# A change to a kernel

A Trainium2 kernel in raw Bass. Each change is traced through the code before it is run; then its result is given, and at the end why.

## The inputs

From the reference program:

~~~python
kernel_name = 'mk_early_fusion_d2_tok_img768_r4_841083'
~~~

The reference program's inputs, by name, type and shape:

~~~text
x: float32 [64, 3, 64, 64]
txt: float32 [64, 32, 192]
L0_tok_conv_w: float32 [192, 3, 16, 16]
L0_tok_conv_b: float32 [192]
L0_tok_pos_table: float32 [1024, 192]
L0_attn_ln1_w: float32 [192]
L0_attn_ln1_b: float32 [192]
L0_attn_ln2_w: float32 [192]
L0_attn_ln2_b: float32 [192]
L0_attn_decay: float32 [192]
L0_attn_first: float32 [192]
L0_attn_Wk_a: float32 [192, 192]
L0_attn_Wv_a: float32 [192, 192]
L0_attn_Wr_a: float32 [192, 192]
L0_attn_Wo_a: float32 [192, 192]
L0_attn_Wk_f: float32 [768, 192]
L0_attn_Wv_f: float32 [192, 768]
L0_attn_Wr_f: float32 [192, 192]
L0_ffn_w_fc: float32 [768, 192]
L0_ffn_b_fc: float32 [768]
L0_ffn_w_proj: float32 [192, 768]
L0_ffn_b_proj: float32 [192]
L0_ffn_alpha_e: float32 [3]
L0_ffn_alpha_r: float32 [3]
L1_attn_w_in: float32 [576, 192]
L1_attn_w_out: float32 [192, 192]
L1_ffn_router_w: float32 [8, 192]
L1_ffn_w1: float32 [8, 512, 192]
L1_ffn_w2: float32 [8, 192, 512]
~~~

## The kernel

This version passes the check below. Parts that the changes do not touch are left out, as marked.

~~~python
from contextlib import ExitStack
import numpy as np
import concourse.bass as bass
from concourse import mybir
F32 = mybir.dt.float32
BF16 = mybir.dt.bfloat16
U32 = mybir.dt.uint32
I32 = mybir.dt.int32
ALU = mybir.AluOpType
ACT = mybir.ActivationFunctionType
AX = mybir.AxisListType
RMAX = bass.bass_isa.ReduceOp.max
RADD = bass.bass_isa.ReduceOp.add
P = 128
B, T, C = 64, 48, 192
TP, TX = 16, 32
HC = C // 2
NG, GB = 8, 8
GT = GB * T
NT = 3 * NG
KC = 768 // P
HID = 768
HCH = HID // P
ROWS = GB + GB // 2
# ... lines 25 to 27 left out
NH, DH = 12, 16
MAGIC = 12582912.0
EMBEDS, RATIOS = (96, 144, 192), (2, 3, 4)
NE, ID = 8, 512
# ... lines 32 to 37 left out
NBLK = 2 * B * T // P + NE - 1
# ... lines 39 to 41 left out
NP = B // 2
PP = 112
# ... lines 44 to 52 left out
    def did(self, ins):
        self.n += 1
        ins.then_inc(self.sem, 1)
# ... lines 56 to 59 left out
        self.eng, self.sem, self.per, self.base, self.n = eng, sem, per, 0, 0
    def turn(self, i):
        assert self.n in (0, self.per)
        self.base, self.n = i * self.per, 0
    def did(self, ins):
        self.n += 1
        ins.then_inc(self.sem, 1)
# ... lines 67 to 75 left out
def program(nc, a, out, X_rows, Y_rows):
    ctx = ExitStack()
    with ctx:
        def sb(name, shape, dt=F32, scope=ctx):
            return scope.enter_context(nc.sbuf_tensor(name, shape, dt))
# ... lines 81 to 91 left out
        PS = ctx.enter_context(nc.psum_tensor("PS", [P, 8, 512], F32))
# ... lines 93 to 95 left out
        ident = sb("ident", [P, P])
        identb = sb("identb", [P, P], BF16)
        neghalf = sb("neghalf", [P, 16])
        SC = sb("SC", [P, 26])
# ... lines 100 to 106 left out
        LA = sb("LA", [P, LASIZE], F32, lower)
# ... lines 108 to 112 left out
        with EarlySems() as early:
# ... lines 114 to 119 left out
            attend(nc, straight, early, a, sem, sb, PS, SC, ident, identb, ones, Q, K, V, XT, MX, LA, wf, wout, Qi, KMX, CX)
        channel_norm(nc, straight, sem, sb, PS, SC, H, ident, identb, ones, neghalf, XT, CX, Qi, wout, LA)
        lower.close()
        moe = ExitStack()
        with moe:
# ... lines 125 to 127 left out
                      "to": sb("rows_to", [P, NBLK], U32, moe)}
            PR = sb("PR", [P, NT, NE], F32, moe)
# ... lines 130 to 133 left out
            route(nc, straight, passed, a, sem, sb, PS, H, ident, neghalf, W1, W2, PR, ONE, imp, blocks, X_rows)
            experts(nc, straight, passed, sem, sb, PS, ident, W1, W2, PR, ONE, imp, GK, blocks, X_rows, Y_rows, H, out)
def mix_and_expand(nc, straight, passed, a, sem, sb_, PS, H, ident, identb, ones, neghalf, win, wmax, SC, LAST, LA, Q, K, V,
                   XT, MX, wf):
    scope = ExitStack()
    with scope:
        def sb(name, shape, dt=F32):
            return sb_(name, shape, dt, scope)
        used = [0]
        def low(p, shape):
            n, o = int(np.prod(shape)), used[0]
            used[0] = o + n
            assert used[0] <= LASIZE
            v = LA[0:p, o:o + n]
            names = "abc"[0:len(shape)]
            return v if len(shape) == 1 else v.rearrange("p (%s) -> p %s" % (" ".join(names), " ".join(names)),
                                                         **dict(zip(names[1:], shape[1:])))
        px = low(P, [KC, P])
# ... lines 152 to 166 stand in the diff
        hmask = sb("hmask", [P, HCH, 9])
        gc = sb("gc", [P, 3, HCH])
        gp_ = sb("gp_", [P, HCH, 9])
        cut = sb("cut", [P, 1])
        bfc = sb("bfc", [P, HCH])
        bpr = sb("bpr", [P, C])
        Wf = low(P, [2 * ROWS, TS])
        hc = sb("hc", [P, 3, 3, C])
# ... lines 175 to 183 stand in the diff
        M = low(P, [1 + 2 * ROWS * TS])
        A = low(P, [1 + 2 * ROWS * TS])
        Bd = low(P, [1 + 2 * ROWS * TS])
        E1 = low(P, [2 * ROWS, TS])
        E2 = low(P, [2 * ROWS, TS])
# ... lines 189 to 192 left out
        YP = sb("YP", [P, ROWS, TP])
        YX = sb("YX", [P, ROWS, TX])
# ... lines 195 to 209 left out
        g0 = gl[:, :, :].rearrange("p m t -> p (m t)").rearrange("p (k n) -> p k n", k=3)
        MM = N1[:, 2, :, :]
        hg = cw[:, :, :].rearrange("p (e j) c -> p e j c", e=2)
        top = sb("top", [P, 4, NG])
        vp4 = sb("vp4", [P, NT])
        rs4 = sb("rs4", [P, NT])
# ... lines 216 to 221 stand in the diff
            return ps.rearrange("p k (j c) -> p (k j) c", c=256)[:, 0:3, 0:C]
        def flat(ap):
            return ap.rearrange("p r t -> p (r t)")
        def before(buf):
            v = buf[:, 1:1 + 2 * ROWS * TS].rearrange("p (r t) -> p r t", t=TS)
# ... lines 227 to 232 left out
            return px[:, :, :]
        def first_slot(g):
            return slot(DOWN if g == 1 else FIRST_TURN)
# ... lines 236 to 248 stand in the diff
        END, EARLY = NG - 1, NG - 2
        def opened(g):
            return (2, 0, 3) if g == END else (1, 2, 3)
        def ffn_slot(g):
            return 0 if g == END else 3
        def last_slot(g):
            return 0 if g else 2
        def value_rows(ps):
            return ps[0:HC].rearrange("p k (j c) -> p (k j) c", c=256)[:, :, 0:C]
        with nc.Block() as block:
            @block.sync
# ... lines 260 to 265 stand in the diff
                    load(hc[:, g % 3, 1:3, :], a["text"][g], "text%d" % (g % 3))
                patches(0)
                load(cw[:, :, :], a["conv_w"], "conv_w")
                text(0)
                patches(1)
                text(1)
                load(cb[:, :], a["conv_b"].to_broadcast([P, C]), "positions")
# ... lines 273 to 294 stand in the diff
                    row = h // 2 % 2 * (HC // 2) + h // 4 * DH
                    load(wf[h % 6 * DH:h % 6 * DH + DH, h // 6, :], a["w_out"][row:row + DH, h % 2, :], "wout_in")
                for g in range(2, NG):
                    sp.wait_ge(s["embedded"], g if g > 2 else 1)
# ... lines 299 to 303 left out
            def _(gp):
                def once(ins):
                    ins.then_inc(s["consts"], 1)
# ... lines 307 to 313 left out
                gp.wait_ge(s["consts"], 7)
# ... lines 315 to 337 left out
                def turn(i):
# ... lines 339 to 348 left out
                    if i + 1 < NG:
# ... lines 350 to 352 left out
                        gp.tensor_tensor(out=D1[:, 0, :, :], in0=EX[:, 0, :, :], in1=bf, op=ALU.mult
                                         ).then_inc(s["dpart"], 1)
                        gp.tensor_tensor(out=D1[:, 1, :, :], in0=EX[:, 1, :, :], in1=bb, op=ALU.mult
                                         ).then_inc(s["dpart"], 1)
                    if 0 <= i and i + 2 < NG:
                        first_inverses(i + 2)
                first_inverses(0)
                first_inverses(1)
                def last_inverses(n, r):
                    gp.wait_ge(s["var4s"], n)
                    gp.tensor_tensor(out=rs4[:, r], in0=vp4[:, r],
                                     in1=neghalf[:, 0:1].broadcast_to([P, r.stop - r.start]), op=ALU.pow
# ... lines 365 to 372 left out
                inverse(FFN, "var3", "rstd3", END)
                last_inverses(2, three(EARLY))
                last_inverses(3, three(END))
            @block.tensor
            def _(pe):
# ... lines 378 to 402 stand in the diff
                        pe.wait_ge(s["relu0"], (g - 2) * HCH + 2)
                    turn(hn, first_slot(g), "turned1")
                def keys_values_receptance(g):
# ... lines 406 to 435 stand in the diff
                    turn(hx, slot(ffn_slot(g)), "turned3")
# ... lines 437 to 455 stand in the diff
                        pe.wait_ge(s["w1_ready"], 3 * HCH)
                    if g == END:
                        pe.wait_ge(s["h2"], END)
                    for j in range(3):
                        for m in range(HCH):
# ... lines 461 to 464 left out
                def mix_turn(g):
                    pe.wait_ge(s["norm2"], g * 3 + 3)
                    turn(hx, slot(MIX_TURN), "turned2")
                def mix_up(g):
                    pe.wait_ge(s["hT2"], g * 2 + 2)
                    if g == 0:
# ... lines 471 to 483 stand in the diff
                    elif g == END:
# ... lines 485 to 494 stand in the diff
                    for j in range(3):
                        for m in range(HCH):
                            mm = pe.matmul(slot(DOWN)[:, j // 2, (j % 2) * 256:(j % 2) * 256 + C],
                                           kf[:, m, j * P:(j + 1) * P], wvf[:, m, :],
                                           start=m == 0, stop=m == HCH - 1)
                    mm.then_inc(s["down"], 1)
                def last_turn(g):
                    pe.wait_ge(s["norm4"], g * 3 + 3)
                    if g == 0:
                        pe.wait_ge(s["relu0"], EARLY * HCH + HCH)
                    elif g == 1:
                        pe.wait_ge(s["gelu"], END * HCH + 4)
# ... lines 507 to 513 left out
                def queries_keys(g, k):
                    pe.wait_ge(s["xg"], g * 4 + 4)
                    if g == 0 and k == 0:
                        pe.wait_ge(s["h1"], END)
# ... lines 518 to 526 left out
                def last_values(g):
                    if g == 0:
                        pe.wait_ge(s["gate"], END)
# ... lines 530 to 538 left out
                    mm.then_inc(s["v4"], 1)
                pe.wait_ge(s["conv_w"], 16)
                embed(0)
# ... lines 542 to 548 stand in the diff
                        pe.wait_ge(s["k_in"], (i + 2) * 2)
                        embed(i + 2)
                    if 1 <= i:
# ... lines 552 to 591 left out
            def _(act):
                def mirrored(g, w, ps, dst, got):
                    act.wait_ge(s["kvr"], g * 3 + w + 1)
                    act.activation(dst[:, 0:ROWS, 1:TS], rows(ps)[:, 0:ROWS, 0:T], ACT.Identity
                                   ).then_inc(s[got], 1)
                    act.activation(dst[:, ROWS:2 * ROWS, 1:TS], rows(ps)[:, 0:ROWS, T - 1::-1],
                                   ACT.Identity).then_inc(s[got], 1)
# ... lines 599 to 607 left out
                def receptance(g):
                    act.wait_ge(s["kvr"], g * 3 + 3)
# ... lines 610 to 614 left out
                def decays(g):
                    act.wait_ge(s["e1p"], g + 1)
                    for (src, _), (dst, k) in zip(halves(EV), halves(E1)):
                        act.activation(dst, src, ACT.Exp, bias=rate[:, 0, k:k + 1]).then_inc(s["e1"], 1)
# ... lines 619 to 626 left out
                def first_norms(g):
                    act.wait_ge(s["rstd1"], 4 * g + 4)
                    for j in range(3):
                        t = g * 3 + j
                        act.activation(hn[:, j, :], hc[:, g % 3, j, :], ACT.Identity, scale=rs0[:, t:t + 1],
                                       bias=nm0[:, t:t + 1]).then_inc(s["norm1"], 1)
                def first_inputs(g):
                    for j in range(3):
                        t = g * 3 + j
                        act.activation(x0[:, g % 2, j, :], hc[:, g % 3, j, :], ACT.Identity,
                                       scale=rs[:, FIRST, t:t + 1], bias=nm[:, FIRST, t:t + 1]).then_inc(s["x0"], 1)
                def first_turned(g):
                    act.wait_ge(s["turned1"], g + 1)
                    if g == 1:
                        act.wait_ge(s["kvr"], 3)
# ... lines 642 to 659 stand in the diff
                        act.activation(gl[:, m, :], slot(opened(g)[m // 2])[:, m % 2, 0:GT], ACT.Gelu_apprx_tanh,
                                       bias=bfc[:, m:m + 1]).then_inc(s["gelu"], 1)
                def relu_squared(g):
                    for m in range(HCH):
                        act.wait_ge(s["up"], g * HCH + m + 1)
                        act.activation(kf[:, m, :], slot(UP[m // 2])[:, m % 2, 0:GT], ACT.Relu
                                       ).then_inc(s["relu0"], 1)
                        act.wait_ge(s["relu0"], g * HCH + m + 1)
                        act.activation(kf[:, m, :], kf[:, m, :], ACT.Square).then_inc(s["relu"], 1)
                def gates(g):
                    act.wait_ge(s["gatemm"], g + 1)
                    act.activation(gate[:, :, :], tiles(slot(GATE)), ACT.Tanh, scale=0.5).then_inc(s["gate"], 1)
                def last_turned(g):
                    act.wait_ge(s["turned4"], g + 1)
                    for c in range(2):
                        for j0, j1, t0, t1 in ((0, P, 0, TP), (P, GT, TP, T)):
                            act.activation(XT[:, c, g * GT:(g + 1) * GT].rearrange("p (b t) -> p b t", t=T)[:, :, t0:t1],
                                           slot(last_slot(g))[0:HC, c, j0:j1].rearrange("p (b t) -> p b t", t=t1 - t0),
                                           ACT.Copy).then_inc(s["xg"], 1)
                def queries_keys_in(g, k):
                    if g == 0 and k == 0:
                        act.wait_ge(s["y"], NG * 2)
                    for h in range(2):
                        act.wait_ge(s["qk"], g * 4 + 2 * k + h + 1)
                        act.activation((Q, K)[k][:, h, g * GT:(g + 1) * GT], slot(QK_SLOTS[k])[0:HC, h, 0:GT], ACT.Copy,
                                       scale=wmax[0:HC, 2:3]).then_inc(s["qk_in"], 1)
                def last_values_in(g):
                    act.wait_ge(s["v4"], g + 1)
                    act.activation(V[:, g * 4:(g + 1) * 4, :], value_rows(slot(V4_SLOT)), ACT.Copy,
# ... lines 689 to 695 stand in the diff
                first_inputs(1)
                act.wait_ge(s["setup"], 1)
                for i in range(-1, END):
# ... lines 699 to 744 left out
            def _(v):
                st = straight.on(v)
                def one(ins):
                    st.did(ins)
                    st.settle()
# ... lines 750 to 758 left out
                def apply(n, g, src, rstd, ready):
                    v.wait_ge(s[rstd], g + 1)
                    for j in range(3):
                        t = g * 3 + j
                        v.tensor_scalar(hx[:, j, :], src[:, j, :], mean[:, n, t, 0:1], rs[:, n, t:t + 1],
                                        ALU.subtract, ALU.mult).then_inc(s[ready], 1)
# ... lines 765 to 770 left out
                def place(g):
                    v.wait_ge(s["text%d" % (g % 3)], g // 3 * 16 + 16)
                    v.wait_ge(s["embedded"], g + 1)
# ... lines 774 to 784 left out
                def finished(g):
                    v.wait_ge(s["turned2"], NG if g == EARLY else g + 1)
                    if g == END:
                        v.wait_ge(s["turned3"], END)
# ... lines 789 to 807 left out
                    v.tensor_tensor(EX[:, 0, :, :], mf, MM[:, :, :], ALU.subtract).then_inc(s["mm"], 1)
                    v.tensor_tensor(EX[:, 1, :, :], mb, MM[:, :, :], ALU.subtract).then_inc(s["mm"], 1)
# ... lines 810 to 812 left out
                def mixed(g):
# ... lines 814 to 818 left out
                    if g:
                        v.tensor_tensor(x2b[:, :, :], H[:, three(g - 1), :], bcast(bpr[:, :], 3, 1), ALU.add
                                        ).then_inc(s["x2b"], 1)
                        v.wait_ge(s["turned3"], EARLY if g == END else g)
# ... lines 823 to 833 left out
                def products(g):
                    af, ab = before(A)
# ... lines 836 to 869 left out
                def last_norm(g):
                    v.wait_ge(s["rstd4s"], max(1, g - EARLY + 2))
# ... lines 872 to 880 left out
                def largest(g, k):
                    v.wait_ge(s["qk_in"], g * 4 + 2 * k + 2)
                    st.did(v.tensor_reduce(top[0:HC, k, g:g + 1], (Q, K)[k][:, :, g * GT:(g + 1) * GT], AX.XY, ALU.max,
                                           apply_absolute_value=True))
                def largest_value(g):
                    v.wait_ge(s["v4_in"], g + 1)
# ... lines 887 to 893 stand in the diff
                    for j, r in enumerate(RATIOS):
                        for i, e in enumerate(EMBEDS):
                            st.did(v.tensor_scalar(g0[:, i, 0:r * e], g0[:, i, 0:r * e], aij[:, i, j:j + 1], None,
                                                   ALU.add))
                        st.settle()
                    one(v.tensor_tensor(gp_[:, :, :], hmask[:, :, :],
                                        bcast(aij[:, :, :].rearrange("p i j -> p (i j)"), HCH, 1), ALU.mult))
# ... lines 901 to 916 stand in the diff
                            v.tensor_scalar(w1[:, m, e0:e1], w1[:, m, e0:e1], gc[:, i, m:m + 1], None,
                                            ALU.mult).then_inc(s["w1_ready"], 1)
# ... lines 919 to 925 left out
                def project_largest():
# ... lines 927 to 929 left out
                    v.wait_ge(s["win_in"], 16)
# ... lines 931 to 941 left out
                st.did(v.memset(g0[:, :, :], 0.0))
                st.did(v.memset(top[:, :, :], 0.0))
                st.did(v.memset(MX[:, :], 0.0))
                v.wait_ge(s["positions"], 16 * (GB + 1))
# ... lines 946 to 951 stand in the diff
                    for d in range(2):
                        st.did(v.tensor_scalar(Wf[:, d * ROWS + r0:d * ROWS + r1, :],
                                               Wf[:, d * ROWS + r0:d * ROWS + r1, :], rate[:, 0, k:k + 1], None,
                                               ALU.add))
                st.settle()
                v.wait_ge(s["consts"], 12)
                one(v.memset(Wf[:, :, 0:1], 3 * NEG))
                v.sem_inc(s["setup"], 1)
# ... lines 960 to 987 left out
                v.wait_ge(s["embedded"], NG)
# ... lines 989 to 1015 left out
def attend(nc, straight, early, a, sem, sb_, PS, SC, ident, identb, ones, Q, K, V, XT, MX, LA, wf, wout, Qi, KMX, CX):
    scope = ExitStack()
    with scope:
        def sb(name, shape, dt=F32):
            return sb_(name, shape, dt, scope)
# ... lines 1021 to 1025 left out
        E = LA[:, 0:NS * SETW].rearrange("p (a n) -> p a n", a=NS)
        RS = sb("RS", [P, NS, 2 * NH])
        Vbd = sb("Vbd", [PP, B, C], BF16)
        low = sb("low", [P, NP * C // 2])
# ... lines 1030 to 1034 left out
        odd = sb("odd", [HC, 1])
# ... lines 1036 to 1047 left out
        def rows(n):
            return E[0:PP, n, :].rearrange("p (r n) -> p r n", n=T)
# ... lines 1050 to 1053 left out
        with nc.Block() as block:
# ... lines 1055 to 1072 left out
            def _(pe):
                def scores(turn):
# ... lines 1075 to 1083 left out
                    for slot in range(2):
                        for e in range(2):
                            b = 4 * n + 2 * slot + e
                            tok = slice(b * T, b * T + T)
# ... lines 1088 to 1095 left out
                def move(r):
# ... lines 1097 to 1100 left out
                    for e in range(2):
                        for o in range(2):
                            src = Vi[:, r, :].rearrange("p (k o n) -> p k o n", o=2, n=DH)[:, :, o, :]
                            dst = PS[0:PP, 6 + r % 2, e * C:(e + 1) * C].rearrange(
# ... lines 1105 to 1158 left out
            def _(act):
                def keys(i):
                    act.activation(K[:, :, chunk(i)], K[:, :, chunk(i)], ACT.Identity, scale=SC[0:HC, F_K:F_K + 1],
                                   bias=SC[0:HC, F_M:F_M + 1]).then_inc(s["k_magic"], 1)
                def odd_keys(i):
                    act.wait_ge(s["k_magic"], i + 1)
                    act.activation(KM[:, 1, :, chunk(i)], K[:, :, chunk(i)], ACT.Identity, scale=masks[:, 1:2],
                                   bias=odd[:, 0:1]).then_inc(s["k_odd"], 1)
                def moved(r):
                    act.wait_ge(s["moved"], r + 1)
                    act.activation(Vbd[:, 2 * r:2 * r + 2, :], PS[0:PP, 6 + r % 2, 0:2 * C].rearrange(
                        "p (e n) -> p e n", e=2), ACT.Copy).then_inc(s["vbd"], 1)
                def steps(n):
                    act.wait_ge(s["scores"], NS + n + 1)
                    act.activation(E[0:PP, n, :].rearrange("p (k n) -> p k n", k=3), score_banks(n), ACT.Identity,
                                   scale=SC[0:PP, F_SCORE:F_SCORE + 1], bias=SC[0:PP, F_M:F_M + 1]
# ... lines 1175 to 1187 left out
                def contexts(g):
                    act.wait_ge(s["used"], 2 * g + 2)
                    act.activation(CX[:, :, g * GT:(g + 1) * GT], context_banks(g), ACT.Copy).then_inc(s["cx"], 1)
# ... lines 1191 to 1217 left out
            def _(v):
                st = straight.on(v)
                def one(ins):
                    st.did(ins)
                    st.settle()
# ... lines 1223 to 1236 left out
                def over_partitions(k, src, dst, op):
                    v.tensor_scalar(diag[:, :], ident[:, :], src, None, ALU.mult).then_inc(s["diag"], 1)
                    v.wait_ge(s["spread"], k)
                    one(v.tensor_reduce(dst, PS[:, 7, 0:P], AX.X, op))
                def row_maxima(n):
# ... lines 1242 to 1244 left out
                    v.tensor_reduce(rm[0:PP, n % 4, :], rows(n), AX.X, ALU.max).then_inc(s["rowmax"], 1)
                def row_sums(n):
                    v.wait_ge(s["exp"], n + 1)
                    v.tensor_reduce(sums_of(n), rows(n), AX.X, ALU.add).then_inc(s["sums"], 1)
                def weights(n):
                    v.tensor_tensor(rows(n), rows(n), bcast(sums_of(n), T, 2), ALU.mult).then_inc(s["prod"], 1)
                def integers(n):
# ... lines 1252 to 1254 left out
                    dst = Ai[:, n % 2, :, :].rearrange("p k (o n) -> p k o n", o=2)[:, :, :, 0:T]
                    src = E[0:PP, n, :].rearrange("p (k o n) -> p k o n", o=2, n=T)
# ... lines 1257 to 1351 left out
def channel_norm(nc, straight, sem, sb_, PS, SC, H, ident, identb, ones, neghalf, XT, CX, cT, wout, LA):
    scope = ExitStack()
    with scope:
        def sb(name, shape, dt=F32):
            return sb_(name, shape, dt, scope)
# ... lines 1357 to 1359 left out
        Y = LA[0:HC, 0:2 * B * T].rearrange("p (c n) -> p c n", c=2)
# ... lines 1361 to 1367 left out
        def part(x, g):
            return x[:, :, g * GT:(g + 1) * GT]
        def banks(g):
            return PS[0:HC, 2 * (g % 3):2 * (g % 3) + 2, 0:GT]
        with nc.Block() as block:
# ... lines 1373 to 1403 left out
            def _(act):
                def context_magic(g):
                    act.activation(part(CX, g), part(CX, g), ACT.Identity, scale=SC[0:HC, F_CTX:F_CTX + 1],
                                   bias=SC[0:HC, F_M:F_M + 1]).then_inc(s["c_magic"], 1)
# ... lines 1408 to 1433 left out
            def _(v):
                st = straight.on(v)
                def one(ins):
                    st.did(ins)
                    st.settle()
# ... lines 1439 to 1500 left out
                def rounded(g):
                    v.wait_ge(s["rn_magic"], g + 1)
                    src = part(Y, g).rearrange("p c (b t) -> p c b t", t=T)
# ... lines 1504 to 1517 left out
def route(nc, straight, passed, a, sem, sb_, PS, H, ident, neghalf, W1, W2, PR, ONE, imp, blocks, X_rows):
    scope = ExitStack()
    with scope:
        def sb(name, shape, dt=F32):
            return sb_(name, shape, dt, scope)
# ... lines 1523 to 1545 left out
        t1 = sb("t9", [P, 6, NT])
        cand = sb("cand", [P, NT, NE])
        rest = sb("rest", [P, NT, NE])
# ... lines 1549 to 1552 left out
        slot = sb("slot", [P, 3, CHOICES])
# ... lines 1554 to 1556 left out
        A = sb("A9", [P, CHOICES, P], BF16)
# ... lines 1558 to 1562 left out
        with nc.Block() as block:
            @block.sync
            def _(sp):
                def load(dst, src):
                    sp.dma_start(dst, src).then_inc(s["weights"], 16)
# ... lines 1568 to 1635 left out
            def _(act):
                def apply(q):
                    act.wait_ge(s["shifted"], q + 1)
                    for t in range(q * QT, (q + 1) * QT):
                        act.activation(X[:, t, :], H[:, t, :], ACT.Identity, scale=rstd[:, t:t + 1],
                                       bias=shift[:, t:t + 1]).then_inc(s["applied"], 1)
# ... lines 1642 to 1659 left out
            def _(v):
                st = straight.on(v)
                def one(ins):
                    st.did(ins)
                    st.settle()
# ... lines 1665 to 1694 left out
                def choose(h):
# ... lines 1696 to 1704 left out
                    src = PR
# ... lines 1706 to 1774 left out
                st.did(v.tensor_tensor(blocks["to"][:, :], bt[:, 4, :], bt[:, 1, :], ALU.add))
# ... lines 1776 to 1805 left out
        def sb(name, shape, dt=F32):
            return sb_(name, shape, dt, scope)
# ... lines 1808 to 1814 left out
        hT = sb("hT10", [P, 2, ID])
        yb = sb("yb", [P, 2, C])
        yk = sb("yk", [P, 2, NT, C])
        def part(q):
            return slice(q * QT, (q + 1) * QT)
# ... lines 1820 to 1869 left out
                def up(b, par):
                    pe.wait_ge(s["xT"], b + 1)
                    pe.wait_ge(s["weights"], b + 1)
                    if not static(b) or b >= 2:
                        pe.wait_ge(s["silu"], b - 1)
                    def out(m):
                        return PS[:, 2 + 2 * par + m // 2, (m % 2) * P:(m % 2 + 1) * P]
                    for m in range(2):
                        for half in range(2):
                            k = 2 * half + m
                            pe.matmul(out(k), Wb[:, par, k * P:(k + 1) * P], xT[:, par, 1 - half, :],
                                      start=True, stop=False, skip_group_check=True)
                        for half in range(2):
                            r = slice(64 * half, 64 * half + 64)
                            mm = pe.matmul(out(2 * half + m), Wb[r, par, ID + m * P:ID + (m + 1) * P],
                                           xT[r, par, half, :], start=False, stop=True, skip_group_check=True)
                    mm.then_inc(s["up"], 1)
# ... lines 1887 to 1992 left out
    wo = i["L1_attn_w_out"].T.reshape(3, 2, 2, DH, C).transpose(2, 1, 0, 3, 4)
# ... lines 1994 to 2022 left out
    rows = [nc.dram_tensor(n, shape, F32, kind="Internal").ap()
            for n, shape in (("x_rows", (NE * ROOM, C + 1)), ("y_rows", (2 * B * T, C)))]
# ... lines 2025 to 2031 left out
~~~

## The check

Each version is built for the chip and then run in the instruction-level simulator with its race detector on. The run must end, and the outputs must be finite and agree with the reference within bounds. A version can fail by a data race, a semaphore race, a deadlock, NaN or inf, wrong values, a read of memory that it has not written, or a refusal by the build. The simulator fills memory that was never written with NaN and refuses most reads of bytes that still belong to an earlier tile.

## Change 1, to the kernel above

~~~diff
--- before.py
+++ after.py
@@ -152,15 +152,16 @@
         cw = sb("cw", [P, KC, C])
         pos = sb("pos", [P, C])
         cb = sb("cb", [P, C])
-        lnv = sb("lnv", [HC, 4, 2])
-        wkvr = low(HC, [2, 3 * C]).rearrange("p c (w n) -> p c w n", w=3)
+        lnv = sb("lnv", [P, 2, 4])
+        lnr = sb("lnr", [P, 2, 4, 2])
+        wkvr = low(P, [5, C])
         wo = sb("wo", [P, 2, C])
-        wkf = sb("wkf", [HC, 2, HID])
-        wrf = sb("wrf", [HC, 2, C])
+        wkf = sb("wkf", [P, HID + HID // 2])
+        wrf = sb("wrf", [P, 2, C])
         wvf = sb("wvf", [P, HCH, C])
         dec = sb("dec", [P, 2, 2])
         rate = sb("rate", [P, 2, 2])
-        w0 = sb("w0", [HC, 2, HID])
+        w0 = sb("w0", [P, HID + HID // 2])
         w1 = sb("w1", [P, HCH, C])
         alpha = sb("alpha", [P, 2, 3])
         aij = sb("aij", [P, 3, 3])
@@ -175,9 +176,9 @@
         x0 = sb("x0", [P, 2, 3, C])
         hn = sb("hn", [P, 3, C])
         hx = sb("hx1", [P, 3, C])
-        hT = low(HC, [2, GT])
-        hT2 = sb("hT2", [HC, 2, GT])
-        xf = sb("xf", [HC, 2, GT])
+        hT = low(P, [2, GT])
+        hT2 = sb("hT2", [P, 2, GT])
+        xf = sb("xf", [P, 2, GT])
         KK = low(P, [2 * ROWS, TS])
         VV = low(P, [2 * ROWS, TS])
         SR = low(P, [ROWS, T])
@@ -216,6 +217,12 @@
         FIRST, MIXED, FFN = 0, 1, 2
         def slot(k):
             return PS[:, 2 * k:2 * k + 2, :]
+        def rest(odd):
+            return slice(0, 64) if odd else slice(64, P)
+        def wide(w, odd):
+            return w[:, 0:HID].rearrange("p (k e n) -> p k e n", e=2, n=P)[:, :, odd, :]
+        def narrow(w, odd):
+            return w[rest(odd), HID:HID + HID // 2].rearrange("p (k n) -> p k n", n=P)
         def rows(ps):
             return ps.rearrange("p k (r t) -> p (k r) t", t=64)
         def tiles(ps):
@@ -236,13 +243,13 @@
         def embedding(g):
             return slot(DOWN if g == 1 else ATTN)[:, 1, 256:256 + C]
         s = {n: sem("p1_" + n) for n in (
-            "first", "second", "text0", "text1", "text2", "conv_w", "positions", "kvr_w", "mix_w", "alphas", "late", "win_in", "decfirst", "consts", "setup", "embedded",
+            "first", "second", "text0", "text1", "text2", "conv_w", "positions", "kvr_w", "ln_in", "lnv", "mix_w", "alphas", "late", "win_in", "decfirst", "consts", "setup", "embedded",
             "var1", "var2", "var3", "rstd1", "rstd2", "rstd3", "x0", "norm1", "norm2", "norm3",
             "turned1", "turned2", "turned3", "hT", "hT2", "xf", "kvr", "k_in", "v_in", "r_in", "m", "e1p", "d2",
             "e1", "e2", "ev", "mm", "ex", "b_scan", "a_scan", "dpart", "y", "attn", "x1", "xh", "up", "relu0",
             "relu", "gatemm", "gate", "down", "ff", "h1", "x2b", "upf", "gelu", "downf", "h2", "w0_ready", "w1_ready", "wmaxes",
             "wmax_all", "var4s", "rstd4s", "norm4", "turned4", "xg", "wout_in", "qk", "qk_in", "v4", "v4_in")}
-        NL = 6
+        NL = 14
         K_SLOT, V_SLOT, R_SLOT, ATTN, MIX_TURN, FIRST_TURN = 0, 1, 2, 0, 0, 2
         UP, GATE, DOWN, CLOSE = (2, 3, 0), 1, 3, 1
         QK_SLOTS, V4_SLOT = (3, 2), 1
@@ -260,6 +267,15 @@
             def _(sp):
                 def load(dst, src, ready):
                     sp.dma_start(dst, src).then_inc(s[ready], 16)
+                def split(dst, src, ready):
+                    def columns(odd):
+                        return src.rearrange("p c (k e n) -> p c k e n", e=2, n=P)[:, :, :, odd, :]
+                    load(wide(dst, 0)[0:HC], columns(0)[:, 0], ready)
+                    load(wide(dst, 0)[HC:P], columns(0)[0:P - HC, 1], ready)
+                    load(wide(dst, 1)[0:P - HC], columns(1)[64:HC, 0], ready)
+                    load(wide(dst, 1)[P - HC:P], columns(1)[:, 1], ready)
+                    load(narrow(dst, 0), columns(0)[P - HC:HC, 1], ready)
+                    load(narrow(dst, 1), columns(1)[0:64, 0], ready)
                 def patches(g):
                     load(patch(g), a["patches"][g], "second" if g == 1 else "first")
                 def text(g):
@@ -273,22 +289,33 @@
                 for k in range(GB):
                     load(pos[TP * k:TP * (k + 1), :], a["pos"], "positions")
                 load(dec[:, :, :], a["decfirst"], "decfirst")
-                load(lnv[:, :, :], a["ln"], "kvr_w")
-                load(wkvr[:, :, :, :], a["w_kvr"], "kvr_w")
+                for dst, src in ((lnr[0:HC, 0], a["ln"]), (lnr[HC:P, 0], a["ln"][0:P - HC]),
+                                 (lnr[0:P - HC, 1], a["ln"][64:HC]), (lnr[P - HC:P, 1], a["ln"])):
+                    load(dst, src, "ln_in")
+                for dst, src in ((wkvr[0:HC, 0:3:2, :], a["w_kvr"][:, 0, 0:3:2, :]),
+                                 (wkvr[HC:P, 0:3:2, :], a["w_kvr"][0:P - HC, 1, 0:3:2, :]),
+                                 (wkvr[0:P - HC, 1, :], a["w_kvr"][64:HC, 0, 1, :]),
+                                 (wkvr[P - HC:P, 1, :], a["w_kvr"][:, 1, 1, :]),
+                                 (wkvr[64:P, 3:5, :], a["w_kvr"][P - HC:HC, 1, 0:3:2, :]),
+                                 (wkvr[0:64, 3, :], a["w_kvr"][0:64, 0, 1, :])):
+                    load(dst, src, "kvr_w")
                 load(alpha[:, 0, :], a["alpha_e"].to_broadcast([P, 3]), "alphas")
                 load(alpha[:, 1, :], a["alpha_r"].to_broadcast([P, 3]), "alphas")
                 load(hmask[:, :, :], a["hmask"], "alphas")
-                load(cut[:, :], a["cut"], "alphas")
+                load(cut[P - HC:P, :], a["cut"][0:HC, :], "alphas")
+                load(cut[0:P - HC, :], a["cut"][0:P - HC, :], "alphas")
                 text(2)
                 load(wo[:, 0, :], a["Wo"][0:P, :], "mix_w")
                 load(wo[0:64, 1, :], a["Wo"][P:C, :], "mix_w")
                 load(wo[64:P, 1, :], a["Wo"][P:C, :], "mix_w")
-                load(wkf[:, :, :], a["Wk_f"], "mix_w")
+                split(wkf, a["Wk_f"], "mix_w")
                 load(bfc[:, :], a["b_fc"], "late")
                 load(bpr[:, :], a["b_proj"].to_broadcast([P, C]), "late")
-                load(wrf[:, :, :], a["Wr_f"], "late")
+                for dst, src in ((wrf[0:HC, 0, :], a["Wr_f"][:, 0, :]), (wrf[HC:P, 0, :], a["Wr_f"][0:P - HC, 1, :]),
+                                 (wrf[0:P - HC, 1, :], a["Wr_f"][64:HC, 0, :]), (wrf[P - HC:P, 1, :], a["Wr_f"][:, 1, :])):
+                    load(dst, src, "late")
                 load(wvf[:, :, :], a["Wv_f"], "late")
-                load(w0[:, :, :], a["w_fc"], "late")
+                split(w0, a["w_fc"], "late")
                 load(w1[:, :, :], a["w_proj"], "late")
                 load(win[:, :, :], a["w_in"], "win_in")
                 for h in range(NH):
@@ -378,25 +405,22 @@
                 def turn(src, dst, turned):
                     for c in range(2):
                         for j in range(3):
-                            mm = pe.transpose(dst[0:HC, c, j * P:(j + 1) * P], src[:, j, c * HC:(c + 1) * HC],
-                                              ident[:, :])
+                            mm = pe.transpose(dst[:, c, j * P:(j + 1) * P], src[:, j, c * 64:c * 64 + P], ident[:, :])
                     mm.then_inc(s[turned], 1)
+                def third(bank, w, x, k, done):
+                    for m in range(3 * k, 3 * k + 3):
+                        pe.matmul(bank(m), w[:, m * P:(m + 1) * P], x[:, m % 2, :],
+                                  start=True, stop=False, skip_group_check=True)
+                    for m in range(3 * k, 3 * k + 3):
+                        r = rest(m % 2)
+                        pe.matmul(bank(m), w[r, HID + m // 2 * P:HID + (m // 2 + 1) * P], x[r, 1 - m % 2, :],
+                                  start=False, stop=True, skip_group_check=True).then_inc(s[done], 1)
                 def embed(g):
                     pe.wait_ge(s["second" if g == 1 else "first"], 16 if g <= 1 else g * 16)
                     for k in range(KC):
                         mm = pe.matmul(embedding(g), patch(g)[:, k, :], cw[:, k, :],
                                        start=k == 0, stop=k == KC - 1, skip_group_check=True)
                     mm.then_inc(s["embedded"], 1)
-                def part(w, ps):
-                    r = rows(ps)
-                    for c in range(2):
-                        pe.matmul(r[:, 0:GB, 0:T], wkvr[:, c, w, 0:P], hT[:, c, :], start=c == 0, stop=c == 1)
-                    for half in range(2):
-                        tok = slice(half * GT // 2, (half + 1) * GT // 2)
-                        for c in range(2):
-                            mm = pe.matmul(r[64 * half:64 * half + 64, GB:ROWS, 0:T], wkvr[:, c, w, P:C],
-                                           hT[:, c, tok], start=c == 0, stop=c == 1)
-                    mm.then_inc(s["kvr"], 1)
                 def first_turn(g):
                     pe.wait_ge(s["norm1"], g * 3 + 3)
                     if 0 <= g - 2:
@@ -406,30 +430,46 @@
                     pe.wait_ge(s["hT"], g * 4 + 4)
                     if g >= 2:
                         pe.wait_ge(s["relu0"], (g - 1) * HCH)
-                    part(0, slot(K_SLOT))
-                    if g >= 2:
                         pe.wait_ge(s["gate"], g - 1)
-                    part(1, slot(V_SLOT))
-                    part(2, slot(R_SLOT))
+                    def up(w):
+                        return rows(slot((K_SLOT, V_SLOT, R_SLOT)[w]))[:, 0:GB, 0:T]
+                    def low(w, half):
+                        return rows(slot((K_SLOT, V_SLOT, R_SLOT)[w]))[64 * half:64 * half + 64, GB:ROWS, 0:T]
+                    def tokens(half):
+                        return slice(half * GT // 2, (half + 1) * GT // 2)
+                    for w in range(3):
+                        pe.matmul(up(w), wkvr[:, w, 0:P], hT[:, w % 2, :], start=True, stop=False, skip_group_check=True)
+                    for w in range(3):
+                        r = rest(w % 2)
+                        pe.matmul(up(w), wkvr[r, 3 + w // 2, 0:P], hT[r, 1 - w % 2, :],
+                                  start=False, stop=True, skip_group_check=True)
+                    for w in range(3):
+                        for half in range(2):
+                            pe.matmul(low(w, half), wkvr[:, w, P:C], hT[:, w % 2, tokens(half)],
+                                      start=True, stop=False, skip_group_check=True)
+                    for w in range(3):
+                        r = rest(w % 2)
+                        for half in range(2):
+                            mm = pe.matmul(low(w, half), wkvr[r, 3 + w // 2, P:C], hT[r, 1 - w % 2, tokens(half)],
+                                           start=False, stop=True, skip_group_check=True)
+                        mm.then_inc(s["kvr"], 1)
                 def attention(g):
                     pe.wait_ge(s["y"], g * 2 + 2)
                     if g == 0:
-                        pe.wait_ge(s["mix_w"], 64)
-                    for j, (Y, r0, nr) in enumerate(((YP, 0, 8), (YX, 0, 4), (YX, 4, 4))):
-                        Y = Y[:, :, :]
-                        up = Y[:, r0:r0 + nr, :].rearrange("p r t -> p (r t)")
-                        low = Y[:, GB:ROWS, :].rearrange("p r t -> p (r t)")
-                        o = slot(ATTN)[:, j // 2, (j % 2) * 256:(j % 2) * 256 + C]
-                        pe.matmul(o, up, wo[:, 0, :], start=True, stop=False,
+                        pe.wait_ge(s["mix_w"], 16 * 9)
+                    def to(j):
+                        return slot(ATTN)[:, j // 2, (j % 2) * 256:(j % 2) * 256 + C]
+                    def flow(Y, r0, r1):
+                        return Y[:, r0:r1, :].rearrange("p r t -> p (r t)")
+                    for j, (Y, r0, r1) in enumerate(((YP, 0, 8), (YX, 0, 4), (YX, 4, 8))):
+                        pe.matmul(to(j), flow(Y, r0, r1), wo[:, 0, :], start=j != 1, stop=False, skip_group_check=True)
+                    for j in (1, 2):
+                        r = slice(64 * (j - 1), 64 * j)
+                        pe.matmul(to(j), flow(YX, GB, ROWS)[r, :], wo[r, 1, :], start=False, stop=True,
                                   skip_group_check=True)
-                        if j == 0:
-                            for q in (0, 64):
-                                mm = pe.matmul(o[q:q + 64, :], low[q:q + 64, :], wo[q:q + 64, 1, :],
-                                               start=False, stop=True, skip_group_check=True)
-                        else:
-                            q = 64 * (j - 1)
-                            mm = pe.matmul(o, low[q:q + 64, :], wo[q:q + 64, 1, :],
-                                           start=False, stop=True, skip_group_check=True)
+                    for r in (slice(0, 64), slice(64, P)):
+                        mm = pe.matmul(to(0)[r, :], flow(YP, GB, ROWS)[r, :], wo[r, 1, :], start=False, stop=True,
+                                       skip_group_check=True)
                     mm.then_inc(s["attn"], 1)
                 def ffn_turn(g):
                     pe.wait_ge(s["norm3"], g * 3 + 3)
@@ -437,19 +477,16 @@
                 def ffn_up(g):
                     pe.wait_ge(s["xf"], g * 2 + 2)
                     if g == 0:
-                        pe.wait_ge(s["w0_ready"], 3)
+                        pe.wait_ge(s["w0_ready"], 5)
                     if g < EARLY:
                         pe.wait_ge(s["r_in"], g + 3)
                         pe.wait_ge(s["v_in"], (g + 3) * 2)
                     elif g == EARLY:
                         pe.wait_ge(s["gate"], NG)
-                    for m in range(HCH):
-                        if g == EARLY and m == 4:
+                    for k in range(2):
+                        if g == EARLY and k == 1:
                             pe.wait_ge(s["h1"], NG)
-                        for c in range(2):
-                            mm = pe.matmul(slot(opened(g)[m // 2])[:, m % 2, 0:GT], w0[:, c, m * P:(m + 1) * P],
-                                           xf[:, c, :], start=c == 0, stop=c == 1)
-                        mm.then_inc(s["upf"], 1)
+                        third(lambda m: slot(opened(g)[m // 2])[:, m % 2, 0:GT], w0, xf, k, "upf")
                 def ffn_down(g):
                     pe.wait_ge(s["gelu"], g * HCH + HCH)
                     if g == 0:
@@ -471,13 +508,10 @@
                         pe.wait_ge(s["r_in"], 2)
                     if g == END:
                         pe.wait_ge(s["qk_in"], 4)
-                    for m in range(HCH):
-                        if g == END and m == 2:
-                            pe.wait_ge(s["xf"], EARLY * 2 + 2)
-                        for c in range(2):
-                            mm = pe.matmul(slot(UP[m // 2])[:, m % 2, 0:GT], wkf[:, c, m * P:(m + 1) * P],
-                                           hT2[:, c, :], start=c == 0, stop=c == 1)
-                        mm.then_inc(s["up"], 1)
+                    if g == END:
+                        pe.wait_ge(s["xf"], EARLY * 2 + 2)
+                    for k in range(2):
+                        third(lambda m: slot(UP[m // 2])[:, m % 2, 0:GT], wkf, hT2, k, "up")
                     if g == 0:
                         pe.wait_ge(s["v_in"], 4)
                         pe.wait_ge(s["late"], 16 * NL)
@@ -485,10 +519,16 @@
                         pe.wait_ge(s["v4_in"], 1)
                     else:
                         pe.wait_ge(s["h2"], g)
-                    for j in range(3):
-                        for c in range(2):
-                            mm = pe.matmul(slot(GATE)[:, j // 2, (j % 2) * 256:(j % 2) * 256 + C],
-                                           hT2[:, c, j * P:(j + 1) * P], wrf[:, c, :], start=c == 0, stop=c == 1)
+                    turns = ((0, 0), (2, 1), (1, 0))
+                    for j, odd in turns:
+                        pe.matmul(slot(GATE)[:, j // 2, (j % 2) * 256:(j % 2) * 256 + C],
+                                  hT2[:, odd, j * P:(j + 1) * P], wrf[:, odd, :], start=j != 1, stop=False,
+                                  skip_group_check=True)
+                    for j, odd in turns:
+                        r = rest(odd)
+                        mm = pe.matmul(slot(GATE)[:, j // 2, (j % 2) * 256:(j % 2) * 256 + C],
+                                       hT2[r, 1 - odd, j * P:(j + 1) * P], wrf[r, 1 - odd, :], start=False, stop=True,
+                                       skip_group_check=True)
                     mm.then_inc(s["gatemm"], 1)
                 def mix_down(g):
                     pe.wait_ge(s["relu"], g * HCH + HCH)
@@ -542,7 +582,7 @@
                 embed(1)
                 pe.wait_ge(s["consts"], 12)
                 first_turn(0)
-                pe.wait_ge(s["kvr_w"], 32)
+                pe.wait_ge(s["kvr_w"], 16 * 6)
                 for i in range(-1, END):
                     keys_values_receptance(i + 1)
                     if 0 <= i and i + 2 < NG:
@@ -642,18 +682,18 @@
                     for c in range(2):
                         for j0, j1, t0, t1 in ((0, P, 0, TP), (P, GT, TP, T)):
                             act.activation(hT[:, c, :].rearrange("p (b t) -> p b t", t=T)[:, :, t0:t1],
-                                           first_slot(g)[0:HC, c, j0:j1].rearrange("p (b t) -> p b t", t=t1 - t0),
-                                           ACT.Identity, bias=lnv[:, 1, c:c + 1], scale=lnv[:, 0, c:c + 1]
+                                           first_slot(g)[:, c, j0:j1].rearrange("p (b t) -> p b t", t=t1 - t0),
+                                           ACT.Identity, bias=lnv[:, c, 1:2], scale=lnv[:, c, 0:1]
                                            ).then_inc(s["hT"], 1)
                 def mix_turned(g):
                     act.wait_ge(s["turned2"], g + 1)
                     for c in range(2):
-                        act.activation(hT2[:, c, :], slot(MIX_TURN)[0:HC, c, 0:GT], ACT.Identity,
-                                       bias=lnv[:, 3, c:c + 1], scale=lnv[:, 2, c:c + 1]).then_inc(s["hT2"], 1)
+                        act.activation(hT2[:, c, :], slot(MIX_TURN)[:, c, 0:GT], ACT.Identity,
+                                       bias=lnv[:, c, 3:4], scale=lnv[:, c, 2:3]).then_inc(s["hT2"], 1)
                 def ffn_turned(g):
                     act.wait_ge(s["turned3"], g + 1)
                     for c in range(2):
-                        act.activation(xf[:, c, :], slot(ffn_slot(g))[0:HC, c, 0:GT], ACT.Copy).then_inc(s["xf"], 1)
+                        act.activation(xf[:, c, :], slot(ffn_slot(g))[:, c, 0:GT], ACT.Copy).then_inc(s["xf"], 1)
                 def gelus(g):
                     for m in range(HCH):
                         act.wait_ge(s["upf"], g * HCH + m + 1)
@@ -689,7 +729,7 @@
                                    scale=wmax[0:HC, 2:3]).then_inc(s["v4_in"], 1)
                 act.wait_ge(s["consts"], 12)
                 first_norms(0)
-                act.wait_ge(s["kvr_w"], 32)
+                act.wait_ge(s["lnv"], 5)
                 first_turned(0)
                 first_norms(1)
                 first_inputs(0)
@@ -887,7 +927,7 @@
                     st.did(v.tensor_reduce(top[0:HC, 2, g:g + 1], V[:, g * 4:(g + 1) * 4, :], AX.XY, ALU.max,
                                            apply_absolute_value=True))
                 def choice_factors():
-                    v.wait_ge(s["alphas"], 64)
+                    v.wait_ge(s["alphas"], 80)
                     for i in range(3):
                         st.did(v.tensor_scalar(aij[:, i, :], alpha[:, 1, :], alpha[:, 0, i:i + 1], None, ALU.mult))
                     st.settle()
@@ -901,16 +941,21 @@
                     for i in range(3):
                         st.did(v.tensor_reduce(gc[:, i, :], gp_[:, :, 3 * i:3 * i + 3], AX.X, ALU.add))
                     st.settle()
-                    st.did(v.tensor_tensor(g0[:, 0, :], g0[:, 0, :], g0[:, 1, :], ALU.add))
+                    st.did(v.tensor_tensor(g0[0:HC, 0, :], g0[0:HC, 0, :], g0[0:HC, 1, :], ALU.add))
+                    st.did(v.tensor_copy(g0[HC:P, 0, :], g0[HC:P, 1, :]))
                     one(v.tensor_tensor(gc[:, 1, :], gc[:, 1, :], gc[:, 2, :], ALU.add))
                     st.did(v.tensor_tensor(g0[:, 0, :], g0[:, 0, :], g0[:, 2, :], ALU.add))
                     st.did(v.scalar_tensor_tensor(g0[:, 1, :], g0[:, 1, :], cut[:, 0:1], g0[:, 2, :], ALU.mult,
                                                   ALU.add))
                     one(v.tensor_tensor(gc[:, 0, :], gc[:, 0, :], gc[:, 1, :], ALU.add))
+                    one(v.tensor_copy(g0[0:P - HC, 1, :], g0[0:P - HC, 0, :]))
                 def choice_weights_in():
                     v.wait_ge(s["late"], 16 * NL)
-                    for c in range(2):
-                        v.tensor_tensor(w0[:, c, :], w0[:, c, :], g0[0:HC, c, :], ALU.mult).then_inc(s["w0_ready"], 1)
+                    for odd in range(2):
+                        v.tensor_tensor(wide(w0, odd), wide(w0, odd), wide(g0[:, odd, :], odd), ALU.mult
+                                        ).then_inc(s["w0_ready"], 1)
+                        v.tensor_tensor(narrow(w0, odd), narrow(w0, odd), wide(g0[:, 1 - odd, :], odd)[rest(odd)],
+                                        ALU.mult).then_inc(s["w0_ready"], 1)
                     v.tensor_tensor(bfc[:, :], bfc[:, :], gc[:, 0, :], ALU.mult).then_inc(s["w0_ready"], 1)
                     for i, (e0, e1) in enumerate(((0, 96), (96, 144), (144, 192))):
                         for m in range(HCH):
@@ -946,6 +991,10 @@
                 one(v.tensor_tensor(pos[:, :], pos[:, :], cb[:, :], ALU.add))
                 place(0)
                 first_moments(0)
+                v.wait_ge(s["ln_in"], 64)
+                for r, ab, c in ((slice(0, HC), 0, 0), (slice(HC, P), 0, 1), (slice(0, P - HC), 1, 0),
+                                 (slice(P - HC, 64), 1, 1), (slice(64, P), 1, 1)):
+                    v.tensor_copy(lnv[r, ab, :], lnr[r, ab, :, c]).then_inc(s["lnv"], 1)
                 v.wait_ge(s["decfirst"], 16)
                 one(v.tensor_scalar(rate[:, :, :], dec[:, :, :], 1.0 / T, None, ALU.mult))
                 for k, (r0, r1) in enumerate(((0, GB), (GB, ROWS))):
~~~

### Trace

1. The hunks in order.
- Buffers: `lnv` becomes `[P, 2, 4]` and `lnr` is new. `wkvr` is `low(P, [5, C])`; `wkf` and `w0` are `[P, 1152]`; `wrf`, `hT`, `hT2` and `xf` take 128 partitions.
- Helpers `rest`, `wide` and `narrow`.
- Semaphores `ln_in` and `lnv`; `NL` 6 to 14.
- Sync: `split`, and the loads of `lnr`, `wkvr`, `cut`, `wkf`, `wrf` and `w0` in pieces.
- PE: `turn` writes 128 rows; `third` is new; the key/value, attention, ffn_up, mix_up and gate loops are regrouped, and some waits move.
- ACT: full-partition evacuations, and a wait on `lnv`.
- DVE: `alphas` 80, `g0` rebuilt, `w0` scaled in four parts, five copies into `lnv`.

2. Layout. `src[:, j, c * 64:c * 64 + P]` puts channels 0..127 in chunk 0 and 64..191 in chunk 1. An even product takes all of chunk 0 plus `rest(0)` = rows 64..127 of chunk 1, channels 128..191. An odd one takes all of chunk 1 plus rows 0..63 of chunk 0, channels 0..63. Each covers 192 channels once.

3. Do the weights match? The source channel is c*96+p.
- `split`, even wide: rows 0..95 take 0..95, and rows 96..127 take `columns(0)[0:P - HC, 1]` = 96..127.
- Odd wide: rows 0..31 take `[64:HC, 0]` = 64..95, and rows 32..127 take 96..191.
- Even narrow: rows 64..127 take `[P - HC:HC, 1]` = 128..191. Odd narrow: rows 0..63 take 0..63.
- `third` reads `HID + m // 2 * P`, the k index of `narrow`. For m=0, 3 and 5 this gives even block 0, odd block 1 and odd block 2, correct.
- `wrf` has the same two wide maps, and its narrow parts are rows 64..127 of chunk 1 and 0..63 of chunk 0, already loaded.
- `wkvr`: w=0 and 2 even, w=1 odd. Narrow index `3 + w // 2` gives 3, 3, 4; w=0 reads the high half of 3, w=1 the low half, w=2 the high half of 4. Loads into `[64:P, 3:5, :]` and `[0:64, 3, :]` cover these. The low half of 4 is never read.

4. Counts. `kvr_w`: 6 loads, wait 96. `ln_in`: 4, wait 64. `mix_w`: 3 for `wo` plus 6, wait 144. `alphas`: 2+1+2 = 5, wait 80. `late`: bfc, bpr, 4, wvf, 6, w1 = 14 = `NL`. `w0_ready`: 4 plus bfc = 5. `lnv`: 5. Each of these DMA waits asks for the full total, so completion order does not matter.

5. `lnv`. (0..95, 0, c0) gives channels 0..95. (96..127, 0, c1) reads `ln[0:32]`, giving 96..127. (0..31, 1, c0) gives 64..95. Rows 32..63 and 64..127 of chunk 1 give 96..191 from `ln[p-32]`. All 128 rows are written before `act.wait_ge(s["lnv"], 5)`. The span 32..127 is cut in two, so no copy starting at 32 exceeds 32 partitions. Scale is column 0 and bias column 1, as in the old first index. The `ln_in` loads sit before any printed sync wait, so DVE is not stuck there.

6. `g0`. Rows 0..95 of chunk 0 become g0+g1, rows 96..127 become g1, then, after `one`, g2 is added. Chunk 1 is g1*cut+g2 with `cut[32:128]` taking the old channels 96..191. Rows 0..31 (channels 64..95) are then replaced from chunk 0, after a settle and with a settle of their own. The filler in `cut[0:32]` is finite and its result is overwritten. The copy that reads g1 is settled before `scalar_tensor_tensor` writes g1. The narrow products use chunk `1 - odd`, matching step 2. The Trainium skill's VectorE page warns that a same-engine read after write is not safe by DRAIN alone; `one` supplies the waits.

7. Accumulation bits, by the Trainium skill's PSUM page: `first_mm` clears the whole bank over the written quadrants.
- `third`: each m has its own bank, and every opener has start=True, so three groups can be open together.
- Keys: `up(w)` is the slot's first bank (8 rows of 64), `low` the second; halves 0 and 1 occupy quadrants 0-1 and 2-3. No opener clears another's bits.
- Attention: outputs 0 and 1 share a bank. j=0 starts, j=1 has `start=j != 1` False and finds its columns 256..447 clear, so it overwrites; j=2 has its own bank.
- Gate: order 0, 2, 1; j=1 again follows j=0's clear. All are correct.

8. Row tiles: can two 64-row matmuls of different halves meet in one bank × quadrant?
- `third` and the keys: adjacent small ones with different halves go to different banks; the two `low` halves share one row half.
- Gate: outputs 0 and 1 both use rows 64..127.
- Attention: j=1 uses rows 0..63 in bank 0, j=2 rows 64..127 in bank 1, then `to(0)[0:64]` rows 0..63, then `to(0)[64:128]` rows 64..127. The last pair lies in different quadrants. Does the last meet j=1? `to(0)[0:64]` stands between on j=1's own rows, and matmuls start and complete in program order, so j=1 has streamed before it. Overlap of the tail looks unlikely, but no printed semaphore excludes it.

9. Moved waits. `gate >= g - 1` now precedes the K part. Can ACT need K(g) before gates(g-2)? The ACT loop body is left out. The K part already waited `relu0 >= (g - 1) * HCH`, so `relu_squared(g - 2)` precedes it, and `gates(g - 2)` depends on the same `mix_up`. A deadlock would need ACT to place K's evacuation between these two; nothing printed shows that. In `mix_up(END)` the `xf` wait moves from m=2 to the start; `relu_squared` is one contiguous loop, so ACT could not do `ffn_turned` between its m=1 and m=2 before either. `h1` moves from m=4 to m=3: `gelus` is contiguous too, so the same holds.

10. Slot reuse. `kvr` now rises three times at the end, each on a w's last low matmul; matmuls complete in order, so `up(w)` and both halves are finished. `hT` is rewritten at g=1 after `kvr >= 3`, the last reader. K's slot is 0, V's 1, R's 2: the `relu0` and `gate` waits precede all three.

11. `turn` now fills rows 96..127. Is a reader expecting the old layout left? `last_turned` reads `[0:HC, c, ...]`, and the body of `last_turn` is left out; whether it calls `turn` is not seen. The three printed calls all have evacuations changed to 128 rows, and `lnv`, `hT2` and `xf` follow.

12. Space: `wkf` and `w0` each fall from 6144 to 4608 bytes per partition, `wkvr` from 1152 to 960 words; `lnr` adds 64 bytes. Stepped slices already occur, in `T - 1::-1`.

13. Weighing. No printed line shows a fault. The riskiest new accesses are the shared-bank openers in attention and gate, closed by `start=j != 1` with j=0 issued first. The remaining doubts are the earlier `gate` wait and the unprinted `last_turn`. The forecast is a pass.

Verdict before the run: it passes the check (chance of passing: 80 in 100).

### Result

The version passed the check. It also gave the right result on a Trainium2 chip.

## Why change 1 passed

A near version failed with a data race:

~~~text
RaceCondition: Serialization hazard (Pool instruction with Q7 core 6 reading SBUF partitions 96-111 then Pool instruction with Q7 core 0 reading SBUF partitions 96-111): the earlier instruction is Pool instruction #14 and engine Pool is only synchronized with Pool instructions through #11 when the current instruction issues; two Q7 cores both reading, or both writing, the same 16 SBUF partitions at the same time can corrupt data and hang the Pool engine (seen on trn2 hardware). Make the Pool engine wait for the earlier instruction's completion before it issues the current one.
Earlier instruction:
[cut]
~~~

From that version to this one:

~~~diff
--- before.py
+++ after.py
@@ -384,8 +384,4 @@
                     if 0 <= i and i + 2 < NG:
                         first_inverses(i + 2)
-                gp.wait_ge(s["ln_in"], 64)
-                for r, ab, c in ((slice(0, HC), 0, 0), (slice(HC, P), 0, 1), (slice(0, P - HC), 1, 0),
-                                 (slice(P - HC, 64), 1, 1), (slice(64, P), 1, 1)):
-                    gp.tensor_copy(lnv[r, ab, :], lnr[r, ab, :, c]).then_inc(s["lnv"], 1)
                 first_inverses(0)
                 first_inverses(1)
@@ -996,4 +992,8 @@
                 place(0)
                 first_moments(0)
+                v.wait_ge(s["ln_in"], 64)
+                for r, ab, c in ((slice(0, HC), 0, 0), (slice(HC, P), 0, 1), (slice(0, P - HC), 1, 0),
+                                 (slice(P - HC, 64), 1, 1), (slice(64, P), 1, 1)):
+                    v.tensor_copy(lnv[r, ab, :], lnr[r, ab, :, c]).then_inc(s["lnv"], 1)
                 v.wait_ge(s["decfirst"], 16)
                 one(v.tensor_scalar(rate[:, :, :], dec[:, :, :], 1.0 / T, None, ALU.mult))
~~~

The place nearest to breaking is the fill of `lnv`, five small copies whose slices start at partitions 0, 96, 0, 32 and 64. In the near version these are `gp.tensor_copy(lnv[r, ab, :], lnr[r, ab, :, c])` with no wait between them.

The message states the deciding rule: two Q7 cores reading, or both writing, the same 16 partitions at once can corrupt data and hang Pool, so Pool must wait for the earlier instruction. In a Pool compute instruction the cores count from the operand's start partition. A copy starting at 0 reaches 96-111 with core 6; one starting at 96 reaches it with core 0. The message's order, core 6 then core 0, fits a full-height earlier Pool instruction or the `slice(0, HC)`-type starts only if they reach 96; `slice(0, HC)` stops at 95. So the earlier one is likely a Pool instruction before the loop, in left-out lines, and the later one likely the `slice(HC, P)` copy.

In the passing version the copies are `v.tensor_copy(...)` on VectorE, which has no Q7 cores. Their inputs are held by `v.wait_ge(s["ln_in"], 64)` (four loads of 16), and their reader by `act.wait_ge(s["lnv"], 5)` (five copies).

The trace in hindsight. Step 5 closed the `lnv` fill by counts and coverage, but did not weigh which engine runs the copies, which is what the near version turns on.

Step 8's conclusion holds for this version, but not because `to(0)[0:64]` stands between on rows 0..63 like j=1: by the Trainium skill's PSUM page, the collision in one bank × quadrant is between writes from different row tiles of one tiling mode, and step 8 did not compare the modes. The step left an overlap of j=1's tail with the last matmul as unlikely, not excluded; this version passed the check and gave the right result on the chip.

Steps 9 and 11 rested on left-out lines (the ACT loop body, `last_turn`); the pass settles both doubts for this version.

To carry over. When small copies with differing start partitions are added, check which engine runs them: on Pool, instructions whose starts differ, neighbours or not, can put two Q7 cores on the same 16 partitions, and then need a wait or an explicit drain between them.
